# A change to a kernel

A Trainium2 kernel in Tile. Each change is traced through the code before it is run; then its result is given, and at the end why.

## The reference

~~~python
import numpy as np
import jax
import jax.numpy as jnp
def _softmax(x, axis=-1):
    return jax.nn.softmax(x, axis=axis)
def _gelu(x):
    return jax.nn.gelu(x, approximate=True)
def _silu(x):
    return jax.nn.silu(x)
def _sigmoid(x):
    return jax.nn.sigmoid(x)
def _layernorm(x, axis=-1, eps=1e-05):
    m = jnp.mean(x, axis=axis, keepdims=True)
    v = jnp.var(x, axis=axis, keepdims=True)
    return (x - m) / jnp.sqrt(v + eps)
def _scatter_add(tgt, idx, src, axis=0):
    return tgt.at[idx].add(src)
def _segment_sum(src, seg, n):
    return jax.ops.segment_sum(src, seg, n)
kernel_name = 'mk_xattn_seq_d1_seqx_r2_d3dc25'
def setup_inputs(seed: int=0):
    np.random.seed(seed)
    _w = jnp.asarray
    def _rec_inputs():
        import jax
        import jax.numpy as jnp
        _rk = jax.random.key(seed)
        x = -0.0003929 + 0.9999 * jax.random.normal(jax.random.fold_in(_rk, 1), (8, 512, 1024), jnp.float32)
        _lenS = 512 - jax.random.randint(jax.random.fold_in(_rk, 7), (8,), 0, max(1, 512 // 4) + 1, jnp.int32)
        _lenS2 = 512 - jax.random.randint(jax.random.fold_in(_rk, 8), (8,), 0, max(1, 512 // 4) + 1, jnp.int32)
        _ctx_2048P = jax.random.normal(jax.random.fold_in(_rk, 11), (8, 16, 1024), jnp.float32)
        _ctx_2048c = jax.random.dirichlet(jax.random.fold_in(_rk, 511), 0.3 * jnp.ones((16,), jnp.float32), (8, 512))
        _ctx_2048t = jnp.einsum('bsk,bkd->bsd', _ctx_2048c, _ctx_2048P)
        _ctx_2048t = _ctx_2048t * jax.lax.rsqrt(jnp.mean(jnp.square(_ctx_2048t)) + 1e-12) * 0.953939
        ctx_2048 = 2.81802e-05 + 1.00001 * (_ctx_2048t + 0.3 * jax.random.normal(jax.random.fold_in(_rk, 611), (8, 512, 1024), jnp.float32))
        return (x, ctx_2048)
    x, ctx_2048 = _rec_inputs()
    def _L0_xattn_setup():
        import jax, jax.numpy as jnp
        import numpy as np
        B, C1, C2, N = (8, 512, 512, 1024)
        D = C2 // 8
        key = jax.random.key(seed)
        ks = jax.random.split(key, 8)
        s1 = 1.0 / np.sqrt(C1)
        s2 = 1.0 / np.sqrt(C2)
        return {'x1': jax.random.normal(ks[0], (B, C1, N), jnp.float32), 'x2': jax.random.normal(ks[1], (B, C2, N), jnp.float32), 'Wq': jax.random.uniform(ks[2], (D, C1), jnp.float32, -s1, s1), 'bq': jax.random.uniform(ks[3], (D,), jnp.float32, -s1, s1), 'Wk': jax.random.uniform(ks[4], (D, C2), jnp.float32, -s2, s2), 'bk': jax.random.uniform(ks[5], (D,), jnp.float32, -s2, s2), 'Wv': jax.random.uniform(ks[6], (C1, C2), jnp.float32, -s2, s2), 'bv': jax.random.uniform(ks[7], (C1,), jnp.float32, -s2, s2)}
    _L0_xattn_all = _L0_xattn_setup()
    _L0_xattn_in = {k: v for k, v in _L0_xattn_all.items() if k in ('Wq', 'bq', 'Wk', 'bk', 'Wv', 'bv')}
    del _L0_xattn_all
    return {'x': x, 'ctx_2048': ctx_2048, 'L0_xattn_Wq': _L0_xattn_in['Wq'], 'L0_xattn_bq': _L0_xattn_in['bq'], 'L0_xattn_Wk': _L0_xattn_in['Wk'], 'L0_xattn_bk': _L0_xattn_in['bk'], 'L0_xattn_Wv': _L0_xattn_in['Wv'], 'L0_xattn_bv': _L0_xattn_in['bv']}
def reference(x, ctx_2048, L0_xattn_Wq, L0_xattn_bq, L0_xattn_Wk, L0_xattn_bk, L0_xattn_Wv, L0_xattn_bv):
    import jax
    import jax.numpy as jnp
    def _L0_xattn_ref(x1, x2, Wq, bq, Wk, bk, Wv, bv):
        import jax, jax.numpy as jnp
        import numpy as np
        B, C1, C2, N = (8, 512, 512, 1024)
        D = C2 // 8
        q = jnp.einsum('bcn,dc->bnd', x1, Wq) + bq
        k = jnp.einsum('bcn,dc->bdn', x2, Wk) + bk[:, None]
        v = jnp.einsum('bcn,dc->bdn', x2, Wv) + bv[:, None]
        attn = jax.nn.softmax(jnp.einsum('bnd,bdm->bnm', q, k), axis=2)
        attn_out = jnp.einsum('bcm,bnm->bcn', v, attn)
        return attn_out + x1
    x = _L0_xattn_ref(x, ctx_2048, L0_xattn_Wq, L0_xattn_bq, L0_xattn_Wk, L0_xattn_bk, L0_xattn_Wv, L0_xattn_bv)
    return x
_drawn_inputs = setup_inputs
def setup_inputs(seed=0):
    import zlib
    import numpy as np
    out = dict(_drawn_inputs(seed))
    spreads = {}
    factors = {'L0_xattn_bq': 2.746, 'L0_xattn_bk': 8.0}
    for name, (base, spread) in spreads.items():
        noise = np.random.default_rng([zlib.crc32(name.encode()), seed]).standard_normal(out[name].shape)
        drawn = base * np.exp(spread * noise) if base else spread * noise
        out[name] = jnp.asarray(drawn.astype(out[name].dtype))
    for name, factor in factors.items():
        out[name] = (out[name] * factor).astype(out[name].dtype)
    return out
~~~

## The kernel

This version passes the check below. Parts that the changes do not touch are left out, as marked.

~~~python
from contextlib import ExitStack
import concourse.bass as bass
import concourse.tile as tile
from concourse import mybir
from concourse.bass import ts
from concourse.bass_isa import ReduceOp
from concourse._compat import with_exitstack
F32 = mybir.dt.float32
AF = mybir.ActivationFunctionType
ALU = mybir.AluOpType
@with_exitstack
def kernel_body(
    ctx: ExitStack,
    tc: tile.TileContext,
    x1: bass.AP,
    x2: bass.AP,
    x2T: bass.AP,
    wqk: bass.AP,
    bqk: bass.AP,
    wvT: bass.AP,
    bv: bass.AP,
    out: bass.AP,
):
    nc = tc.nc
    P = 128
    B, C, N = x1.shape
    D = wqk.shape[3]
    CT = C // P
    H = 512
    MH = N // P // 2
    WARM = 12
    lo, hi = slice(0, D), slice(D, 2 * D)
    const = ctx.enter_context(tc.tile_pool(name="const", bufs=1))
    sb = ctx.enter_context(tc.tile_pool(name="sb", bufs=1))
    dram = ctx.enter_context(
        tc.tile_pool(name="dram", bufs=2, space=bass.MemoryType.DRAM)
    )
    ps_s = ctx.enter_context(
        tc.tile_pool(name="ps_s", bufs=4, space=bass.MemoryType.PSUM)
    )
    ps_a = ctx.enter_context(
        tc.tile_pool(name="ps_a", bufs=1, space=bass.MemoryType.PSUM)
    )
    wqk_sb = const.tile([P, 2, CT, D], F32, name="wqk_sb")
    bqk_sb = const.tile([P, 2], F32, name="bqk_sb")
    wq_sb, wk_sb = wqk_sb[:, 0], wqk_sb[:, 1]
    bq_sb, bk_sb = bqk_sb[:, 0:1], bqk_sb[:, 1:2]
    bv_sb = const.tile([P, CT], F32, name="bv_sb")
    w = {
        k: const.tile([P, 2, C // 2], F32, name=f"w_{k}")
        for k in ("11", "12", "21", "22", "S1", "S2", "S4")
    }
    def load_values():
        for r in range(2):
            for k in range(2):
                nc.sync.dma_start(w[f"{r + 1}{k + 1}"], wvT[r, k])
    def left_sums(a, *ks):
        for k in ks:
            if k == "S3":
                nc.vector.tensor_tensor(a["21"], a["11"], a["21"], ALU.subtract)
                a["S3"] = a["21"]
            elif k == "S4":
                nc.vector.tensor_tensor(a[k], a["12"], a["S2"], ALU.subtract)
            else:
                x, y = {"S1": ("21", "22"), "S2": ("11", "S1")}[k]
                nc.vector.tensor_tensor(a[k], a[x], a[y], ALU.subtract)
    def value_sums(*ks):
        for k in ks:
            out, x, y, op = {
                "S1": ("S1", "21", "22", ALU.add),
                "S2": ("S2", "S1", "11", ALU.subtract),
                "S3": ("21", "11", "21", ALU.subtract),
                "S4": ("S4", "12", "S2", ALU.subtract),
            }[k]
            nc.vector.tensor_tensor(w[out], w[x], w[y], op)
        w["S3"] = w["21"]
    class Batch:
        def __init__(self, b):
            self.b = b
            self.a, self.e, self.t, self.y, self.o = {}, {}, {}, {}, {}
            self.mx, self.top, self.den, self.few, self.rden, self.row = {}, {}, {}, {}, {}, {}
            self.tmp, self.bank = {}, {}
            self.inner = {}
            self.six = 2 <= b < B - 2
            self.one = b >= 1
            self.three = 1 <= b < B - 1
    def load_x(s, x):
        s.x = sb.tile([P, CT, N], F32, tag="x", name=f"x_{s.b}_{x.tensor.name}")
        for c in range(CT):
            nc.sync.dma_start(s.x[:, c, :], x[s.b, ts(c, P), :])
    def load_a(s, *ks):
        for k in ks:
            s.a[k] = sb.tile(
                [P, MH, C // 2], F32, tag=f"a{k}", name=f"a{k}_{s.b}", bufs=1 + (k[0] == "2")
            )
            nc.sync.dma_start(s.a[k], x2T[s.b, int(k[0]) - 1, int(k[1]) - 1])
    def sum_a(s, *ks):
        for k in ks:
            if k != "S3":
                s.a[k] = sb.tile([P, MH, C // 2], F32, tag=f"a{k}", name=f"a{k}_{s.b}")
        left_sums(s.a, *ks)
    def copied_s4(s):
        s.a["S4"] = sb.tile([P, MH, C // 2], F32, tag="aS4", name=f"aS4_{s.b}")
        nc.scalar.mul(s.a["S4"], s.a["S2"], -1.0)
    def add_s4(s):
        nc.gpsimd.dma_start(s.a["S4"], x2T[s.b, 0, 1], accum_op=ALU.add)
    def begin_s1(s):
        s.a["S1"] = sb.tile([P, MH, C // 2], F32, tag="aS1", name=f"aS1_{s.b}")
        nc.scalar.mul(s.a["S1"], s.a["22"], -1.0)
    def end_s1(s):
        nc.gpsimd.dma_start(s.a["S1"], x2T[s.b, 1, 0], accum_op=ALU.add)
    def negate(s, k):
        if k == "S2":
            s.a[k] = sb.tile([P, MH, C // 2], F32, tag="aS2", name=f"aS2_{s.b}")
        else:
            s.a[k] = s.a["21"]
        nc.scalar.mul(s.a[k], s.a["S1" if k == "S2" else "21"], -1.0)
    def add_11(s, k):
        nc.gpsimd.dma_start(s.a[k], x2T[s.b, 0, 0], accum_op=ALU.add)
    def project(s, nm, w_sb, bank=None):
        if bank:
            ps = ps_a.tile([P, H], F32, tag=bank, name=f"ps_{nm}_{s.b}")
        else:
            ps = ps_s.tile([P, H], F32, tag="s", name=f"ps_{nm}_{s.b}")
# ... lines 125 to 134 left out
    def queries(s, bank=None):
        ps = project(s, "q", wq_sb, bank)
        s.q = sb.tile([P, N], F32, tag="q", name=f"q_{s.b}", bufs=2)
        def evict():
            halves = ((0, lo, hi), (1, hi, lo))
            for h, r, o in halves:
                nc.scalar.activation(
                    s.q[r, ts(h, H)], ps[r, :], AF.Identity, bias=bq_sb[r, :]
                )
            for h, r, o in halves:
                nc.sync.dma_start(s.q[o, ts(h, H)], s.q[r, ts(h, H)])
        return evict
    def keys(s, bank=None):
        ps = project(s, "k", wk_sb, bank)
        s.k = sb.tile([P, H], F32, tag="k", name=f"k_{s.b}")
        nc.scalar.activation(s.k, ps, AF.Identity, bias=bk_sb)
    def scores(s, h, i, bank=None, parts=(slice(0, 512),)):
        if i == 0:
            s.e[h] = sb.tile([P, 2, MH, H], F32, tag=f"e{h}", name=f"e_{s.b}_{h}")
        e = s.e[h]
        name = f"{s.b}_{h}_{i}"
        ps = [
            ps_a.tile([P, H], F32, tag=f"{bank}{g}", name=f"ps_s{bank}{g}_{name}")
            if bank else ps_s.tile([P, H], F32, tag="s", name=f"ps_s{g}_{name}")
            for g in range(2)
        ]
        def score(n):
            for g, r in ((0, lo), (1, hi)):
                nc.tensor.matmul(
                    ps[g][:, n], s.k[r, ts(i, P)], s.q[r, ts(h, H)][:, n], start=True, stop=True
                )
        for n in parts:
            score(n)
        def copy(*halves):
            for g in halves or range(2):
                nc.scalar.copy(e[:, g, i, :], ps[g])
        copy.ps, copy.score = ps, score
        return copy
    def fold(s, h, i, kind, op):
        e = s.e[h]
        if i == 1:
            s.mx[h] = sb.tile([P, 2, H], F32, tag="fold", name=f"{kind}_{s.b}_{h}", bufs=2)
        f = s.mx[h]
        nc.vector.tensor_tensor(f, e[:, :, 0, :] if i == 1 else f, e[:, :, i, :], op)
    def folds(s, h, kind, op, to=MH):
        for i in range(1, to):
            fold(s, h, i, kind, op)
            yield
    def fold_halves(s, h, op):
        f = s.mx[h]
        nc.vector.tensor_tensor(f[:, 0, :], f[:, 0, :], f[:, 1, :], op)
    def highest(s, h, halves=True):
        if halves:
            fold_halves(s, h, ALU.max)
        s.top[h] = sb.tile([P, H], F32, tag="top", name=f"top_{s.b}_{h}", bufs=2)
        nc.gpsimd.partition_all_reduce(s.top[h], s.mx[h][:, 0, :], P, ReduceOp.max)
    def total(s, h):
        fold_halves(s, h, ALU.add)
        reduce_total(s, h)
    def sum_1(s):
        t = s.t["T3"]
        s.mx[1] = sb.tile([P, 2, H], F32, tag="fold", name=f"sum_{s.b}_1", bufs=2)
        nc.vector.tensor_tensor(s.mx[1], t[:, 0:2, :], t[:, 2:4, :], ALU.add)
        fold_halves(s, 1, ALU.add)
    def total_1(s):
        sum_1(s)
        reduce_total(s, 1)
    def reduce_total(s, h):
        s.den[h] = sb.tile([P, H], F32, tag="den", name=f"den_{s.b}_{h}", bufs=2)
        nc.gpsimd.partition_all_reduce(s.den[h], s.mx[h][:, 0, :], P, ReduceOp.add)
        s.few[h] = sb.tile([P, H // P], F32, tag="few", name=f"few_{s.b}_{h}", bufs=2)
        nc.gpsimd.dma_start(
            s.few[h], s.den[h][0:1, :].rearrange("o (p f) -> o p f", p=P)
        )
    def invert(s, h):
        nc.vector.reciprocal(s.few[h], s.few[h])
        s.row[h] = row = dram.tile([1, H], F32, tag="row", name=f"row_{s.b}_{h}")
        nc.gpsimd.dma_start(row.rearrange("o (p f) -> (o p) f", p=P), s.few[h])
    def spread(s, h):
        s.rden[h] = s.den[h]
        nc.gpsimd.dma_start(s.rden[h], s.row[h].broadcast_to([P, H]))
    def shares(s, h):
        invert(s, h)
        spread(s, h)
    def first_exponentials(s, g, i):
        e = s.e[0][:, g, i, :]
        nc.vector.tensor_tensor(e, e, s.top[0], ALU.subtract)
        nc.scalar.activation(e, e, AF.Exp)
    def lower(s, h, i):
        e = s.e[h][:, :, i, :]
        top = s.top[h].unsqueeze(1).to_broadcast([P, 2, H])
        nc.vector.tensor_tensor(e, e, top, ALU.subtract)
    def lowers(s, h, of, to):
        for i in range(of, to):
            lower(s, h, i)
            yield
    def exponential(s, h, i):
        e = s.e[h][:, :, i, :]
        nc.scalar.activation(e, e, AF.Exp)
    def exponentials(s, h, i):
        lower(s, h, i)
        exponential(s, h, i)
    def right_sums(t, k):
        x, y = {"T1": ("12", "11"), "T2": ("T1", "22"), "T3": ("22", "12")}[k]
        nc.vector.tensor_tensor(t[k], t[x], t[y], ALU.subtract if k == "T1" else ALU.add)
    def open_t(s):
        for n in ("T1", "T2"):
            s.t[n] = sb.tile([P, MH, H], F32, tag=f"e{n}", name=f"e{n}_{s.b}")
        e0, e1 = s.e[0], s.e[1]
        s.t |= {"11": e0[:, 0], "12": e1[:, 0], "21": e0[:, 1], "22": e1[:, 1]}
        s.t["T3"] = s.t["12"]
    def copy_t4(s, parts=(0, 2)):
        if parts[0] == 0:
            s.t["T4"] = sb.tile([P, MH, H], F32, tag="eT4", name=f"eT4_{s.b}")
        t4 = s.t["T4"]
        for i in parts:
            nc.scalar.mul(t4[:, i : i + 2, :], s.t["21"][:, i : i + 2, :], -1.0)
    def add_t4(s):
        t4 = s.t["T4"]
        for i in (0, 2):
            nc.gpsimd.dma_start(t4[:, i : i + 2, :], s.t["T2"][:, i : i + 2, :], accum_op=ALU.add)
    def sum_t3(s, i):
        t3 = s.t["T3"][:, i : i + 2, :]
        nc.gpsimd.dma_start(t3, s.t["22"][:, i : i + 2, :], accum_op=ALU.add)
    def copy_u6(s, j):
        if j == 0:
            s.tmp[6] = sb.tile([P, 2, H], F32, tag="u6", name=f"uy6_{s.b}")
        nc.scalar.copy(s.tmp[6][:, j, :], s.bank["a", j])
    def copy_u1(s, j):
        if j == 0:
            s.tmp[1] = sb.tile([P, 2, H], F32, tag="y22" if s.six else "yT1", name=f"uy1_{s.b}")
        nc.scalar.copy(s.tmp[1][:, j, :], s.bank["a", j])
    def sum_e(s, *ks):
        order = [(k, i) for i in (0, 2) for k in ks]
        for k, i in order if s.b == 0 else sorted(order):
            right_sums({n: v[:, i : i + 2, :] for n, v in s.t.items()}, k)
    def half_sums(s, part, *ks):
        for k in ks:
            right_sums({n: v[:, part, :] for n, v in s.t.items()}, k)
    def parts_6(s, k0):
        def part(j, k):
            nc.tensor.matmul(
                s.bank["a", j], s.a["S2"][:, k, ts(j, P)], s.t["T2"][:, k, :], start=False, stop=False, skip_group_check=True
            )
# ... lines 279 to 283 left out
        s.tmp[6] = sb.tile([P, 2, H], F32, tag="u6", name=f"uy6_{s.b}")
# ... lines 285 to 288 left out
    def keys_parts(s):
        ps = ps_s.tile([P, H], F32, tag="s", name=f"ps_k_{s.b}")
        s.k = sb.tile([P, H], F32, tag="k", name=f"k_{s.b}")
        def add(*tiles):
            for c in tiles:
                for h, r in ((0, lo), (1, hi)):
                    nc.tensor.matmul(
                        ps[r, :], wk_sb[:, c, :], s.x[:, c, ts(h, H)], start=(c == 0), stop=(c == CT - 1)
                    )
            if c == CT - 1:
                nc.scalar.activation(s.k, ps, AF.Identity, bias=bk_sb)
        return add
    def sum_y(s, k):
        y = s.y
        if k == "T2":
            for n in ("T1", "T2", "T4"):
                y[n] = sb.tile([P, 2, H], F32, tag=f"y{n}", name=f"y{n}_{s.b}")
            nc.vector.tensor_tensor(y["T2"], y["11"], y["T3"], ALU.add)
        else:
            nc.vector.tensor_tensor(y[k], y["22" if k == "T1" else "21"], y["T2"], ALU.subtract)
    HALVES = left, right = slice(0, H // 2), slice(H // 2, H)
    MULT = {
# ... lines 311 to 318 left out
    def o_bank(s, bank):
        return {"a": "c", "c": "a"}[bank] if s.b == B - 1 else bank
    def multiply(s, stage, i, left, right, n_k, hook=None, rows=range(2)):
# ... lines 322 to 327 left out
        for j in rows:
            if opens:
                s.bank[bank, j] = ps_a.tile(
# ... lines 331 to 342 left out
            if i in (1, 6, 5):
                if j == 0:
                    s.tmp[i] = sb.tile([P, 2, H], F32, tag=f"u{i}", name=f"u{stage}{i}_{s.b}")
# ... lines 346 to 348 left out
    def multiply_o1(s):
        for j in range(2):
            s.bank["p", j] = ps = ps_s.tile([P, H], F32, tag="s", name=f"ps_o1{j}_{s.b}")
            for k in range(2):
                nc.tensor.matmul(
                    ps, w["11"][:, k, ts(j, P)], s.y["11"][:, k, :], start=k == 0, stop=False, skip_group_check=True
                )
            s.bank["a", j] = a = ps_a.tile([P, H], F32, tag=f"a{j}", name=f"ps_oa{j}_{s.b}_1")
            nc.scalar.copy(a, ps)
    LEFT = (
# ... lines 359 to 362 left out
    )
    def weave(*streams):
        streams = list(streams)
        while streams:
            for stream in list(streams):
                if next(stream, "end") == "end":
                    streams.remove(stream)
    def singly(*operations):
        for operation in operations:
            operation()
            yield
    def in_turn(*streams):
        for stream in streams:
            yield from stream
    def left_stream(s, i, x, tag):
        v = {f"{p + 1}{q + 1}": x[:, ts(q, MH // 2), ts(p, P)] for p in range(2) for q in range(2)}
        sums = sb.tile([P, 4, MH // 2, P], F32, tag=tag, name=f"aI{i}_{s.b}")
        s.inner[i] = v
        for z, (k, x, y, op) in enumerate(LEFT):
            v[k] = sums[:, z]
            nc.vector.tensor_tensor(v[k], v[x], v[y], op)
            yield
    def inner_left(s, i, x, tag):
        weave(left_stream(s, i, x, tag))
    def right_stream(s, i, x, *tags):
        half = x.shape[1] // 2
        v = {f"{q + 1}{r + 1}": x[:, ts(q, half), ts(r, H // 2)] for q in range(2) for r in range(2)}
        last = 4 // len(tags)
        shape = [P, last, half, H // 2]
        sums = [sb.tile(shape, F32, tag=t, name=f"eI{i}{t}_{s.b}") for t in tags]
        both, t2, t4 = sums[0][:, 0:2], sums[-1][:, last - 2], sums[-1][:, last - 1]
        part = x.rearrange("p (q k) (r n) -> p q k r n", q=2, r=2)
        nc.vector.tensor_tensor(
            both, part[:, :, :, 1, :], part[:, 0].rearrange("p k r n -> p r k n"), ALU.subtract
        )
        s.inner[i, "t"] = v | {"T1": both[:, 0], "T3": both[:, 1], "T2": t2, "T4": t4}
        yield
        nc.vector.tensor_tensor(t2, both[:, 0], v["22"], ALU.subtract)
        yield
        nc.vector.tensor_tensor(t4, v["21"], t2, ALU.add)
        yield
    def inner_right(s, i, x, *tags):
        weave(right_stream(s, i, x, *tags))
    def inner_product(s, i, z, ps, opens, *copies):
        ka, kb, _, _ = MULT[z]
        n_k = s.inner[i][ka].shape[1]
        for k in range(n_k):
            nc.tensor.matmul(
                ps,
                s.inner[i][ka][:, k, :],
                s.inner[i, "t"][kb][:, k, :],
                start=opens and k == 0,
                stop=z in (2, 3, 4) and k == n_k - 1,
                skip_group_check=True,
            )
        for copy in copies:
            nc.scalar.copy(copy, ps)
    def inner_parts(s, i):
        ks = ("third", "chain") if i in ((1, 6, 7) if s.six else (2, 7)) else ("chain", "third")
        of = {k: ps_s.tile([P, H], F32, tag="s", name=f"ps_i{i}{k}_{s.b}")[:, left] for k in ks}
        return of["chain"], of["third"]
    def left_values(i, k):
        x = w[k]
        inner_w[i] = v = {f"{p + 1}{q + 1}": x[:, q : q + 1, ts(p, P)] for p in range(2) for q in range(2)}
        over = k == "11"
        sums = const.tile([P, 4 - over, 1, P], F32, name=f"w_I{k}")
        for z, (k, x, y, op) in enumerate(LEFT[1:] + LEFT[:1]):
            v[k] = v["21"] if over and z == 3 else sums[:, z]
            nc.vector.tensor_tensor(v[k], v[x], v[y], op)
            yield
    ORDER573 = (
        (5, 0), (5, 1), (7, 1), (7, 7), (3, 7), (3, 1), "hook0", (7, 6), (7, 2), (5, 2), (7, 5), (7, 4),
        (3, 6), (3, 2), (7, 3), "seven", (5, 3), (3, 4), (3, 5), (4, 0), (3, 3), "three", (4, 1), (4, 2), (4, 3),
    )
    def multiply_573(s, hook):
        s.inner["o7"], s.inner["o3"] = inner_w["o7"], inner_w["o3"]
        c = [ps_a.tile([P, H], F32, tag=f"c{j}", name=f"ps_oc{j}_{s.b}_7") for j in range(2)]
        chain, third = inner_parts(s, "o7")
        d = [ps_s.tile([P, H], F32, tag="s", name=f"ps_od{j}_{s.b}_3") for j in range(2)]
        for j in range(2):
            s.bank["c", j], s.bank["d", j] = c[j], d[j]
        v = sb.tile([P, 2, H], F32, tag="aI3", name=f"vo73_{s.b}")[:, 0]
        v7, v3, copy = v[:, left], v[:, right], nc.scalar.copy
        u5 = s.tmp[5] = sb.tile([P, 2, H], F32, tag="u5", name=f"uo5_{s.b}")
        u7 = s.tmp[7] = sb.tile([P, 2, H], F32, tag="r", name=f"uo7_{s.b}")
# ... lines 448 to 464 left out
        def complete(b1, v):
            b = b1.rearrange("p (a n) -> p a n", a=2)
            nc.vector.tensor_tensor(b, b, v.unsqueeze(1).to_broadcast([P, 2, H // 2]), ALU.add)
        for x in ORDER573:
            if x == "seven":
                complete(c[1], v7)
                copy(u7[:, 0, :], c[0])
                yield
            elif x == "three":
                copy(u7[:, 1, :], c[1])
                complete(d[1], v3)
                yield
            elif isinstance(x, str):
                hook(int(x[-1]))
            elif x[0] in (5, 4):
                i, jk = x
                j, k = divmod(jk, 2)
# ... lines 482 to 489 left out
                )
                if i == 5 and k == 1:
                    copy(u5[:, j, :], s.bank[bank, j])
            else:
# ... lines 494 to 498 left out
    def multiply_57(s, hook):
        s.inner["o7"] = inner_w["o7"]
        on, fresh = o_bank(s, "a"), o_bank(s, "c")
        bank = [ps_a.tile([P, H], F32, tag=f"{fresh}{j}", name=f"ps_o{fresh}{j}_{s.b}_7") for j in range(2)]
        s.bank[fresh, 0], s.bank[fresh, 1] = b0, b1 = bank
        chain, third = inner_parts(s, "o7")
        if s.one:
            v = sb.tile([P, H], F32, tag="top", name=f"vo7_{s.b}", bufs=2)[:, left]
        else:
            v = sb.tile([P, 2, H], F32, tag="aI3", name=f"vo7_{s.b}")[:, 0, left]
        s.tmp[5] = sb.tile([P, 2, H], F32, tag="u5", name=f"uo5_{s.b}")
        def plain(i, j, *ks):
            ps, (ka, kb) = s.bank[on, j], (("S1", "T1"), ("S4", "22"))[i == 3]
            for k in ks:
                nc.tensor.matmul(
                    ps,
                    w[ka][:, k, ts(j, P)],
                    s.y[kb][:, k, :],
                    start=False,
                    stop=i == 3 and k == 1,
                    skip_group_check=True,
                )
            if i == 5 and 1 in ks:
                nc.scalar.copy(s.tmp[5][:, j, :], ps)
        plain(5, 0, 0, 1)
        inner_product(s, "o7", 1, chain, True, b0[:, left])
        inner_product(s, "o7", 7, third, True, v)
        hook(0)
        plain(5, 1, 0)
        inner_product(s, "o7", 6, chain, False, b1[:, left])
        hook(1)
        inner_product(s, "o7", 2, b0[:, left], False)
        plain(5, 1, 1)
        inner_product(s, "o7", 5, chain, False, b0[:, right])
        inner_product(s, "o7", 4, b1[:, left], False)
        nc.scalar.copy(b1[:, right], chain)
        plain(3, 0, 0)
        inner_product(s, "o7", 3, b0[:, right], False)
        plain(3, 0, 1)
        plain(3, 1, 0, 1)
        def complete():
            b = b1.rearrange("p (a n) -> p a n", a=2)
            nc.vector.tensor_tensor(b, b, v.unsqueeze(1).to_broadcast([P, 2, H // 2]), ALU.add)
        return complete
    def multiply_seeded(s, i, v_tag, hooks={}, bank=None):
        bank = bank or MULT[i][2]
        def fresh(j):
            s.bank[bank, j] = ps = ps_a.tile(
                [P, H], F32, tag=f"{bank}{j}", name=f"ps_y{bank}{j}_{s.b}_{i}"
            )
            return ps
        b0 = fresh(0)
        chain, third = inner_parts(s, i)
        if v_tag == "top" or s.b == B - 1 and v_tag == "r":
            v = sb.tile([P, H], F32, tag="top", name=f"v{i}_{s.b}", bufs=2)[:, left]
        else:
            v = sb.tile([P, 2, H], F32, tag=v_tag, name=f"v{i}_{s.b}")[:, 0, left]
        seeded = s.six and i == 5
        if seeded:
            nc.scalar.copy(third, s.v6)
        def step(z, ps, opens, out=None, of=None):
            inner_product(s, i, z, ps, opens)
            if out is not None:
                nc.scalar.copy(out, of)
            if z in hooks:
                hooks[z]()
        step(1, chain, True, b0[:, left], chain)
        step(7, third, not seeded, v, third)
        if s.six and i == 6:
            s.v6 = v
        b1 = fresh(1)
        step(6, chain, False, b1[:, left], chain)
        step(2, b0[:, left], False)
        step(5, chain, False, b0[:, right], chain)
        step(4, b1[:, left], False, b1[:, right], chain)
        step(3, b0[:, right], False)
        def complete(b1=b1):
            b = b1.rearrange("p (a n) -> p a n", a=2)
            nc.vector.tensor_tensor(b, b, v.unsqueeze(1).to_broadcast([P, 2, H // 2]), ALU.add)
        return complete
# ... lines 579 to 590 left out
    def multiply_41(s):
        s.inner["o1"] = inner_w["o1"]
        last = s.b == B - 1
        *inner, four0, four1 = (
            ps_s.tile([P, H], F32, tag="s", name=f"ps_i4{k}_{s.b}")
# ... lines 596 to 598 left out
        c, a = (
            [ps_a.tile([P, H], F32, tag=f"{k}{j}", name=f"ps_o{k}{j}_{s.b}_1") for j in range(2)] for k in (to, grow)
# ... lines 601 to 603 left out
        if last:
            v = sb.tile([P, H], F32, tag="top", name=f"v41_{s.b}", bufs=2)
        else:
            v = sb.tile([P, 2, H], F32, tag="r", name=f"v41_{s.b}")[:, 0]
# ... lines 608 to 639 left out
        def complete(b1, v):
            b = b1.rearrange("p (a n) -> p a n", a=2)
            nc.vector.tensor_tensor(b, b, v.unsqueeze(1).to_broadcast([P, 2, H // 2]), ALU.add)
# ... lines 643 to 662 left out
        complete(four1, v4)
    def join_67(s):
        nc.vector.tensor_tensor(s.tmp[6], s.tmp[6], s.tmp[7], ALU.add)
    def copy_7(s, j):
        if j == 0:
            s.tmp[7] = sb.tile([P, 2, H], F32, tag="u1", name=f"uy7_{s.b}")
        nc.scalar.mul(s.tmp[7][:, j, :], s.bank["c", j], -1.0)
    def evict_t3(s):
        s.y["T3"] = y = sb.tile([P, 2, H], F32, tag="y12", name=f"yT3_{s.b}")
        for j in range(2):
            nc.vector.tensor_tensor(
                y[:, j, :], s.tmp[7][:, j, :], s.bank["c", j], ALU.subtract
            )
    def scale_y(s, *ks):
        for k in ks:
            rden = s.rden[k in ("T3", "22")].unsqueeze(1).to_broadcast([P, 2, H])
            nc.vector.tensor_tensor(s.y[k], s.y[k], rden, ALU.mult)
    RESULT = {"11": ("c", 1), "22": ("c", 5), "12": ("a", None), "21": ("c", 6)}
    def evict_y(s, k):
        bank, add = RESULT[k]
        if k == "21" and s.one:
            bank = "four"
        if k == "22":
            bank, add = "a", 6
        s.y[k] = y = sb.tile([P, 2, H], F32, tag=f"y{k}", name=f"y{k}_{s.b}")
        for j in (1, 0) if bank == "four" else range(2):
            if k == "21":
                nc.vector.tensor_tensor(y[:, j, :], s.tmp[add][:, j, :], s.bank[bank, j], ALU.subtract)
            else:
                nc.vector.tensor_tensor(y[:, j, :], s.bank[bank, j], s.tmp[add][:, j, :], ALU.add)
    def block(s, k, x):
        r, h = int(k[0]) - 1, int(k[1]) - 1
        return x[s.b, 2 * r * P : 2 * (r + 1) * P, ts(h, H)].rearrange("(t p) n -> p t n", p=P)
    def add_x1(s, k):
        nc.gpsimd.dma_start(s.tmp[RESULT[k][1]], block(s, k, x1), accum_op=ALU.add)
    def with_x1(s, k, j):
        r, h = int(k[0]) - 1, int(k[1]) - 1
        x = s.x[:, 2 * r + j, ts(h, H)]
        nc.vector.tensor_tensor(x, x, s.tmp[RESULT[k][1]][:, j, :], ALU.add)
    def evict_o(s, k, hook=None):
        bank, add = RESULT[k] if k != "11" else ("c" if s.one else "p", None)
        if bank != "p":
            bank = o_bank(s, bank)
        if s.three and k in ("12", "22"):
            bank, add = ("d", 5) if k == "12" else ("a", 7)
        r, h = int(k[0]) - 1, int(k[1]) - 1
        def bias(j):
            return bv_sb[:, 2 * r + j : 2 * r + j + 1]
        if s.b == B - 1:
            for j in range(2):
                o = s.x[:, 2 * r + j, ts(h, H)]
                nc.vector.scalar_tensor_tensor(o, s.bank[bank, j], bias(j), o, ALU.add, ALU.add)
                nc.sync.dma_start(out[s.b, ts(2 * r + j, P), ts(h, H)], o)
            return
        if add is None:
            o = sb.tile([P, 2, H], F32, tag="u1" if k == "11" else "r", name=f"r{k}_{s.b}")
            for j in range(2):
                nc.scalar.activation(o[:, j, :], s.bank[bank, j], AF.Identity, bias=bias(j))
                if hook:
                    hook(j)
        else:
            u = s.tmp[add]
            o = sb.tile([P, 2, H], F32, tag="y12", name=f"o{k}_{s.b}") if k == "21" else u
            for j in range(2):
                nc.vector.scalar_tensor_tensor(
                    o[:, j, :], s.bank[bank, j], bias(j), u[:, j, :], ALU.add, ALU.add
                )
        def leave():
            if k != "21":
                nc.gpsimd.dma_start(o, block(s, k, x1), accum_op=ALU.add)
            nc.sync.dma_start(block(s, k, out), o)
        if hook is None and k in ("12", "22"):
            return leave
        leave()
    def finish(s):
        bank = o_bank(s, "c")
        tiles = (
            (0, slice(0, H), s.bank[bank, 0], False),
            (1, left, ps_a.tile([P, H], F32, tag=f"{o_bank(s, 'a')}0", name="ps_last1"), True),
            (1, right, ps_s.tile([P, H], F32, tag="s", name="ps_last2"), True),
# ... lines 743 to 760 left out
    def add_tile(s, h, i):
        nc.gpsimd.dma_start(s.mx[h], s.e[h][:, :, i, :], accum_op=ALU.add)
    def copy_first(s, h):
        s.mx[h] = sb.tile([P, 2, H], F32, tag="fold", name=f"sum_{s.b}_{h}", bufs=2)
        nc.scalar.copy(s.mx[h], s.e[h][:, :, 0, :])
    def sums(s, h):
        for i in range(1, MH):
            fold(s, h, i, "sum", ALU.add)
        total(s, h)
    def head_queries(s, x_sb, h, n, bank=None):
        if bank:
            ps = ps_a.tile([P, H], F32, tag=bank, name=f"ps_q_{s.b}_{h}")
        else:
            ps = ps_s.tile([P, H], F32, tag="s", name=f"ps_q_{s.b}_{h}")
        def add(*tiles):
            for c in tiles:
                for r in (lo, hi):
                    nc.tensor.matmul(
                        ps[r, n], wq_sb[:, c, :], x_sb[:, c, ts(h, H)][:, n], start=(c == 0), stop=(c == CT - 1)
                    )
            if c == CT - 1:
                nc.scalar.activation(s.q[:, ts(h, H)][:, n], ps[:, n], AF.Identity, bias=bq_sb)
        return add
    def head_keys(s, n, bank):
        ps = ps_a.tile([P, H], F32, tag=bank, name=f"ps_k{bank}_{s.b}")
        def add(*tiles):
            for c in tiles:
                for h, r in ((0, lo), (1, hi)):
                    nc.tensor.matmul(
                        ps[r, n], wk_sb[:, c, :], s.x[:, c, ts(h, H)][:, n], start=(c == 0), stop=(c == CT - 1)
                    )
            if c == CT - 1:
                nc.scalar.activation(s.k[:, n], ps[:, n], AF.Identity, bias=bk_sb)
        return add
    def head(s):
        s.q = sb.tile([P, N], F32, tag="q", name=f"q_{s.b}", bufs=2)
        s.k = sb.tile([P, H], F32, tag="k", name=f"k_{s.b}")
        x1_sb = sb.tile([P, CT, N], F32, tag="x", name="x1_head")
        x2_sb = sb.tile([P, 2, MH, H], F32, tag="e1", name="x2_head")
# ... lines 800 to 804 left out
        warm = sb.tile([P, P], F32, tag="y22", name="warm")
        nc.vector.memset(warm, 0.0)
        ps = ps_a.tile([P, H], F32, tag="a0", name="ps_warm")
# ... lines 808 to 830 left out
        s.mx[0] = f = sb.tile([P, 2, H], F32, tag="fold", name=f"max_{s.b}_0", bufs=2)
# ... lines 832 to 867 left out
    def head_second(s, n):
        scores(s, 1, 3)()
        fold(s, 1, 2, "max", ALU.max)
        value_sums("S1", "S2")
        fold(s, 1, 3, "max", ALU.max)
        queries(n)()
        load_x(n, x2)
        highest(s, 1)
        sum_a(s, "S2")
        for i in range(MH - 1):
            exponentials(s, 1, i)
    def scores_and(n, h, i_bank, bank, project):
        for i in range(MH):
            scores(n, h, i, bank if i == i_bank else None)()
        return project()
    def nothing():
        pass
    def period(s, n, nn, nnn):
        late = s.b >= 1
        five = late and n is not None
        def first(i, rows=range(2)):
            multiply(s, "y", i, s.a, s.t, MH, rows=rows)
        def second(i):
            if i == 1:
                multiply_o1(s)
            else:
                multiply(s, "o", i, w, s.y, 2)
        def next_queries():
            evict = queries(nn, "c0")
            load_x(nn, x2)
            if late:
                return evict
            evict()
        def next_keys():
            keys(nn)
            if nnn:
                load_x(nnn, x1)
        def scores_0():
            then = scores_and(n, 0, 1, "c", next_queries if nn else nothing)
            if s.six:
                copy_u6(s, 0)
                copy_u6(s, 1)
                nc.gpsimd.dma_start(s.tmp[6], s.tmp[1], accum_op=ALU.add)
                add_t4(s)
                weave(folds(n, 0, "max", ALU.max), right_stream(s, 7, s.t["T3"], "yT1", "yT2"))
                highest(n, 0)
            elif s.b:
                weave(folds(n, 0, "max", ALU.max), right_stream(s, 7, s.t["T3"], "yT1", "yT2"))
                highest(n, 0)
            return then
        def add_exponential(i):
            exponential(n, 0, i)
            add_tile(n, 0, i)
        def while_11(j):
            if not five:
                if j:
                    early_s2()
            elif j == 0 and nn:
                add_exponential(3)
        def while_57(j):
            if nn:
                exponential(n, 1, j)
            elif j == 0:
                add_exponential(3)
            else:
                exponential(n, 1, 0)
        def early_s2():
            negate(n, "S2")
            add_11(n, "S2")
        def first_sum():
            copy_first(n, 0)
            add_tile(n, 0, 1)
        if not s.t:
            open_t(s)
        if s.b == 0:
            multiply(s, "y", 1, s.a, s.t, MH, hook=lambda: negate(s, "S3"))
            add_11(s, "S3")
            head_second(s, n)
            half_sums(s, slice(0, 1), "T1", "T2")
            half_sums(s, slice(1, 2), "T1", "T2")
            exponentials(s, 1, MH - 1)
            half_sums(s, slice(2, 3), "T1", "T2")
            copied_s4(s)
            add_s4(s)
            copy_t4(s)
            half_sums(s, slice(3, 4), "T1", "T2")
            fold(s, 0, 3, "sum", ALU.add)
            load_a(n, "11")
            weave(left_stream(s, 5, s.a["S1"], "i2"))
            first(2)
            total(s, 0)
            evict_y(s, "11")
            more_keys = keys_parts(n)
            more_keys(0, 1)
# ... lines 962 to 993 left out
        else:
# ... lines 995 to 1031 left out
            if early or n is None:
                invert(s, 0)
            if n is None:
                spread(s, 0)
            if s.six:
                multiply_seeded(s, 6, "top", {6: lambda: copy_t4(s, (0,)), 4: lambda: copy_t4(s, (2,))})
            else:
# ... lines 1039 to 1042 left out
            if n:
                weave(left_stream(s, 7, s.a["S3"], "yT4"))
            if s.six:
                weave(*sums_5)
            else:
                if n:
                    sum_a(s, "S4")
                if s.b == 1:
                    total_1(s)
            if n:
                evict_q = scores_0()
                spread(s, 0)
            if n is None:
                weave(right_stream(s, 7, s.t["T3"], "yT1", "yT2"), left_stream(s, 3, s.a["S4"], "aI3"))
            complete_5 = multiply_seeded(
                s, 5, "r" if s.six else "top", {6: evict_q} if five and nn else {}, "a"
            )
            complete_5()
            if s.b > 1:
                shares(s, 1)
            if n is None:
                for leave in s.leave:
                    leave()
            if n:
                sums_3 = right_stream(s, 3, s.t["22"], "eT1")
                next(sums_3)
                if s.b == 1:
                    shares(s, 1)
                weave(left_stream(s, 3, s.a["S4"], "aI3"), sums_3)
                lower(n, 0, 0)
            else:
                inner_right(s, 3, s.t["22"], "eT1")
            complete_7 = multiply_seeded(s, 7, "y12")
            complete_7()
            hooks = {7: lambda: copy_7(s, 1)}
            if n:
                hooks |= {6: lambda: exponential(n, 0, 0), 4: lambda: exponential(n, 0, 1)}
            copy_7(s, 0)
            if n:
                lower(n, 0, 1)
            if n and nn is None:
                scale_y(s, "11")
                inner_right(s, "o1", s.y["11"], "i2")
            complete_3 = multiply_seeded(s, 3, "r", hooks, "c")
            if n is None:
                scale_y(s, "11")
                inner_right(s, "o1", s.y["11"], "i2")
            join_67(s)
            evict_y(s, "22")
            if n is None:
                inner_right(s, 4, s.t["T4"], "eT2")
            sums_4 = (left_stream(s, 4, s.a["22"], "a12"), right_stream(s, 4, s.t["T4"], "eT2"))
            if n:
                weave(*sums_4)
            complete_3()
            evict_t3(s)
        if n:
            if s.b:
                load_a(n, "11")
            if nn is None:
                load_x(n, x1)
            if nn:
                scores_and(n, 1, 2, "a", nothing)
            else:
# ... lines 1107 to 1112 left out
            if s.b == 0:
                exponential(n, 0, 0)
            elif nn:
                first_sum()
            if nn:
                begin_s1(n)
                end_s1(n)
                next_keys()
        if five and nn is None:
            scale_y(s, "T3")
            fold(n, 1, 1, "max", ALU.max)
            sum_y(s, "T2")
            fold(n, 1, 2, "max", ALU.max)
        elif five:
            scale_y(s, "11")
            weave(
                right_stream(s, "o1", s.y["11"], "i2"),
                in_turn(singly(lambda: scale_y(s, "T3")), folds(n, 1, "max", ALU.max, 2)),
            )
            sum_y(s, "T2")
            fold(n, 1, 2, "max", ALU.max)
            scale_y(s, "22")
        else:
            if late:
                scale_y(s, "T3", "22")
            sum_y(s, "T2")
            if s.b == 0:
                sum_y(s, "T1")
        hooks = {}
        if s.b == 0:
            hooks = {6: lambda: exponential(n, 0, 1), 4: lambda: copy_first(n, 0)}
        if five:
            fold(n, 1, 3, "max", ALU.max)
            products = multiply_41(s)
            next(products)
            highest(n, 1)
            next(products, None)
            if nn is None:
                first_sum()
                begin_s1(n)
                end_s1(n)
        elif late:
            weave(multiply_41(s))
        else:
            multiply_seeded(s, 4, "r", hooks)()
        if n:
            load_a(n, "12")
        if nn:
            load_a(nn, "21", "22")
        evict_y(s, "21")
        scale_y(s, "21")
        if n is None:
            sum_y(s, "T1")
        if five:
            if nn is None:
                scale_y(s, "22")
            sum_y(s, "T1")
            weave(
                in_turn(lowers(n, 0, 2, MH), lowers(n, 1, 0, 2)),
                in_turn(right_stream(s, "o7", s.y["T3"], "eT1"), right_stream(s, "o3", s.y["22"], "eT2")),
            )
        if s.b == 0:
            add_tile(n, 0, 1)
            sum_y(s, "T4")
        if n is None:
            sum_y(s, "T4")
            inner_right(s, "o7", s.y["T3"], "eT1")
        if s.b == 0:
            second(1)
        if s.b == 0:
            exponentials(n, 0, 2)
            exponentials(n, 0, 3)
            add_tile(n, 0, 2)
            weave(folds(n, 1, "max", ALU.max))
            highest(n, 1)
            value_sums("S3", "S4")
            weave(left_values("o7", "21"))
        second(6)
        if five:
            add_exponential(2)
        if s.b == 0:
            add_tile(n, 0, 3)
# ... lines 1195 to 1199 left out
        if s.b == 0:
            lower(n, 1, 0)
            lower(n, 1, 1)
        second(2)
        evict_o(s, "11", while_11 if n else None)
        if n:
            if five:
                sums_1 = left_stream(n, 1, n.a["11"], "i2")
                next(sums_1)
                weave(sums_1, singly(lambda: lower(n, 1, 2), lambda: sum_y(s, "T4")))
        if late:
            if s.three:
                parts = multiply_573(s, while_57)
                next(parts)
            else:
                complete_7 = multiply_57(s, lambda j: None)
            if five:
                while_57(1)
                if nn is None:
                    exponential(n, 1, 1)
                exponential(n, 1, 2)
                early_s2()
        else:
            second(5)
        if s.b == 0:
            exponential(n, 1, 0)
            exponential(n, 1, 1)
        if s.b == 0:
            exponentials(n, 1, 2)
        if n is None:
            for k in ("21", "22"):
                for j in range(2):
                    with_x1(s, k, j)
        if s.three:
            next(parts)
        elif late:
            complete_7()
        else:
            second(7)
        leave = evict_o(s, "22")
        if five:
            exponentials(n, 1, 3)
        if five:
            open_t(n)
            if nn:
                sum_e(n, "T1")
                sum_t3(n, 0)
                sum_t3(n, 2)
        if five:
            leave()
        if s.b == 0:
            exponentials(n, 1, 3)
            inner_left(n, 1, n.a["11"], "i2")
        if n:
            weave(
                in_turn(
                    right_stream(n, 1, n.e[0][:, 0], "yT1", "yT2"), right_stream(n, 2, n.e[0][:, 1], "eT4")
                ),
                left_stream(n, 2, n.a["12"], "aI3" if n.six else "aS4"),
            )
            if s.b == 0:
                second(3)
            last = evict_o(s, "12")
            if five:
                negate(n, "S3")
                add_11(n, "S3")
            n.leave = [last] if five else [leave, last]
            if s.three:
                next(parts, None)
            else:
                second(4)
            total(n, 0)
            evict_o(s, "21")
        else:
            evict_o(s, "12")
            finish(s)
    inner_w = {}
# ... lines 1277 to 1281 left out
_OUT = (8, 512, 1024)
def kernel(x, ctx_2048, L0_xattn_Wq, L0_xattn_bq, L0_xattn_Wk, L0_xattn_bk, L0_xattn_Wv, L0_xattn_bv):
# ... lines 1284 to 1298 left out
    for name, a in laid.items():
        a = _np.ascontiguousarray(a)
        arrays[f"in_{name}_dram"] = a
        args.append(nc.dram_tensor(f"in_{name}_dram", a.shape, mybir.dt.from_np(a.dtype), kind="ExternalInput").ap())
    args.append(nc.dram_tensor("out_0_dram", _OUT, F32, kind="ExternalOutput").ap())
# ... lines 1304 to 1308 left out
~~~

## The check

Each version is built for the chip and then run in the instruction-level simulator with its race detector on. The run must end, and the outputs must be finite and agree with the reference within bounds. A version can fail by a data race, a semaphore race, a deadlock, NaN or inf, wrong values, a read of memory that it has not written, or a refusal by the build. The simulator fills memory that was never written with NaN and refuses most reads of bytes that still belong to an earlier tile. Tile gives a tile its slot at its first write; tiles of one tag take their slots in the order in which the code first writes them, while other ready work may be reordered; a deadlock over slots is found when the kernel is built.

## Change 1, to the kernel above

~~~diff
--- before.py
+++ after.py
@@ -431,8 +431,8 @@
             nc.vector.tensor_tensor(v[k], v[x], v[y], op)
             yield
     ORDER573 = (
-        (5, 0), (5, 1), (7, 1), (7, 7), (3, 7), (3, 1), "hook0", (7, 6), (7, 2), (5, 2), (7, 5), (7, 4),
-        (3, 6), (3, 2), (7, 3), "seven", (5, 3), (3, 4), (3, 5), (4, 0), (3, 3), "three", (4, 1), (4, 2), (4, 3),
+        (5, 0), "hook0", (5, 1), (7, 1), (7, 7), (3, 7), (3, 1), "hook1", (7, 6), (7, 2), (5, 2), (7, 5), (3, 6),
+        (3, 2), (7, 4), (5, 3), "hook2", (7, 3), "seven", (3, 4), (3, 5), (4, 0), (3, 3), "three", (4, 1), (4, 2), (4, 3),
     )
     def multiply_573(s, hook):
         s.inner["o7"], s.inner["o3"] = inner_w["o7"], inner_w["o3"]
@@ -441,7 +441,7 @@
         d = [ps_s.tile([P, H], F32, tag="s", name=f"ps_od{j}_{s.b}_3") for j in range(2)]
         for j in range(2):
             s.bank["c", j], s.bank["d", j] = c[j], d[j]
-        v = sb.tile([P, 2, H], F32, tag="aI3", name=f"vo73_{s.b}")[:, 0]
+        v = sb.tile([P, 2, H], F32, tag="y21", name=f"vo73_{s.b}")[:, 0]
         v7, v3, copy = v[:, left], v[:, right], nc.scalar.copy
         u5 = s.tmp[5] = sb.tile([P, 2, H], F32, tag="u5", name=f"uo5_{s.b}")
         u7 = s.tmp[7] = sb.tile([P, 2, H], F32, tag="r", name=f"uo7_{s.b}")
@@ -472,6 +472,7 @@
                 yield
             elif x == "three":
                 copy(u7[:, 1, :], c[1])
+                yield
                 complete(d[1], v3)
                 yield
             elif isinstance(x, str):
@@ -924,13 +925,10 @@
                     early_s2()
             elif j == 0 and nn:
                 add_exponential(3)
-        def while_57(j):
-            if nn:
-                exponential(n, 1, j)
-            elif j == 0:
+        def while_573(j):
+            exponential(n, 1, j + (nn is None))
+            if nn is None and j == 0:
                 add_exponential(3)
-            else:
-                exponential(n, 1, 0)
         def early_s2():
             negate(n, "S2")
             add_11(n, "S2")
@@ -1057,6 +1055,8 @@
             complete_5 = multiply_seeded(
                 s, 5, "r" if s.six else "top", {6: evict_q} if five and nn else {}, "a"
             )
+            if s.six:
+                inner_left(s, 3, s.a["S4"], "y21")
             complete_5()
             if s.b > 1:
                 shares(s, 1)
@@ -1064,12 +1064,13 @@
                 for leave in s.leave:
                     leave()
             if n:
-                sums_3 = right_stream(s, 3, s.t["22"], "eT1")
-                next(sums_3)
                 if s.b == 1:
                     shares(s, 1)
-                weave(left_stream(s, 3, s.a["S4"], "aI3"), sums_3)
-                lower(n, 0, 0)
+                inner_right(s, 3, s.t["22"], "eT1")
+                if not s.six:
+                    inner_left(s, 3, s.a["S4"], "aI3")
+                for i in range(3):
+                    lower(n, 0, i)
             else:
                 inner_right(s, 3, s.t["22"], "eT1")
             complete_7 = multiply_seeded(s, 7, "y12")
@@ -1079,7 +1080,7 @@
                 hooks |= {6: lambda: exponential(n, 0, 0), 4: lambda: exponential(n, 0, 1)}
             copy_7(s, 0)
             if n:
-                lower(n, 0, 1)
+                lower(n, 0, 3)
             if n and nn is None:
                 scale_y(s, "11")
                 inner_right(s, "o1", s.y["11"], "i2")
@@ -1146,6 +1147,7 @@
             products = multiply_41(s)
             next(products)
             highest(n, 1)
+            inner_right(s, "o7", s.y["T3"], "eT1")
             next(products, None)
             if nn is None:
                 first_sum()
@@ -1168,8 +1170,8 @@
                 scale_y(s, "22")
             sum_y(s, "T1")
             weave(
-                in_turn(lowers(n, 0, 2, MH), lowers(n, 1, 0, 2)),
-                in_turn(right_stream(s, "o7", s.y["T3"], "eT1"), right_stream(s, "o3", s.y["22"], "eT2")),
+                lowers(n, 1, 0, 2),
+                right_stream(s, "o3", s.y["22"], "eT2"),
             )
         if s.b == 0:
             add_tile(n, 0, 1)
@@ -1209,16 +1211,10 @@
                 weave(sums_1, singly(lambda: lower(n, 1, 2), lambda: sum_y(s, "T4")))
         if late:
             if s.three:
-                parts = multiply_573(s, while_57)
+                parts = multiply_573(s, while_573)
                 next(parts)
             else:
                 complete_7 = multiply_57(s, lambda j: None)
-            if five:
-                while_57(1)
-                if nn is None:
-                    exponential(n, 1, 1)
-                exponential(n, 1, 2)
-                early_s2()
         else:
             second(5)
         if s.b == 0:
@@ -1231,20 +1227,19 @@
                 for j in range(2):
                     with_x1(s, k, j)
         if s.three:
+            lower(n, 1, 3)
             next(parts)
-        elif late:
-            complete_7()
-        else:
-            second(7)
-        leave = evict_o(s, "22")
-        if five:
-            exponentials(n, 1, 3)
+            leave = evict_o(s, "22")
+            exponential(n, 1, 3)
+            early_s2()
+        else:
+            if late:
+                complete_7()
+            else:
+                second(7)
+            leave = evict_o(s, "22")
         if five:
             open_t(n)
-            if nn:
-                sum_e(n, "T1")
-                sum_t3(n, 0)
-                sum_t3(n, 2)
         if five:
             leave()
         if s.b == 0:
@@ -1259,6 +1254,8 @@
             )
             if s.b == 0:
                 second(3)
+            if s.three:
+                next(parts)
             last = evict_o(s, "12")
             if five:
                 negate(n, "S3")
@@ -1268,6 +1265,10 @@
                 next(parts, None)
             else:
                 second(4)
+            if five and nn:
+                sum_e(n, "T1")
+                sum_t3(n, 0)
+                sum_t3(n, 2)
             total(n, 0)
             evict_o(s, "21")
         else:
~~~

### Trace

1. Hunks in order.
- ORDER573 is reordered, with hooks 0, 1, 2; it touches PSUM banks a, c, d, chain and third.
- `vo73` moves from tag "aI3" to tag "y21" (pool `sb`, bufs=1).
- An extra `yield` in "three", before `complete(d[1], v3)`.
- `while_573` replaces `while_57`: Exp on `n.e[1]`, index `j + (nn is None)`.
- For `s.six`, `inner_left(s, 3, ..., "y21")` runs before `complete_5()`.
- `inner_right(s, 3, ..., "eT1")`, "aI3" only if not six, `lower(n, 0, 0..2)`.
- `lower(n, 0, 1)` becomes `lower(n, 0, 3)`.
- `inner_right(s, "o7", s.y["T3"], "eT1")` moves inside `multiply_41`'s run.
- The weave loses `lowers(n, 0, 2, MH)` and the o7 stream.
- The `while_57` tail and its `early_s2()` are removed.
- For `s.three`: `lower(n, 1, 3)`, resume, `evict_o "22"`, Exp 3, `early_s2()`; `sum_e`/`sum_t3` removed.
- `next(parts)` before `evict_o(s, "12")`.
- `sum_e`/`sum_t3` reappear after the last resume.

2. Constants. B=8, H=512, MH=1024/128/2=4. `three` and `five` hold for b=1..6, `six` for b=2..5, and `nn is None` within `five` only at b=6.

3. Who holds tag "y21" when `vo73` is first written? `evict_y` allocates `sb.tile([P, 2, H], F32, tag=f"y{k}", ...)`, so `s.y["21"]` is on "y21", one slot. Order for b=2..5, among the printed lines: `aI3_b` (new), `y21_b`, `vo73_b`, `aI3_{b+1}`. For b=1 and b=6, among the printed lines: `y21_b`, then `vo73_b`. Sizes: the sums tile [P, 4, 2, 128] fp32 is 4096 B per partition and [P, 2, 512] is 4096 B, so the tag does not grow.

4. First handover, `aI3_b` to `y21_b`. The sums are last read by `multiply_seeded(s, 3, "r", hooks, "c")`, which is issued before `evict_y(s, "21")` and needs nothing from it. Handover from `vo73_{b-1}`: `v7` and `v3` are last read by the two `complete` calls, both in period b-1. Neither forms a cycle. `s.a["S4"]` is written for six batches in lines left out (995 to 1031); the old code read it a few lines later with no writer printed in between.

5. Second handover, `y21_b` to `vo73_b`. `vo73_b` gets the slot only after every reader of `y21_b` has finished. The printed readers are `scale_y(s, "21")` and `sum_y(s, "T4")`: `y[k], y["22" if k == "T1" else "21"], y["T2"]`, which the code issues in the `sums_1` weave before `multiply_573`. The remaining reader is a matmul. MULT is left out, but the printed names fix the scheme: `multiply_o1` uses `w["11"]` with `y["11"]`; `plain` pairs ("S1","T1") for 5 and ("S4","22") for 3; o7 pairs S3 with T3; stage y pairs `s.a["22"]` with `T4` for 4, and for product 2 `left_stream(n, 2, n.a["12"], ...)` with `n.e[0][:, 1]`, which is `t["21"]`. So stage o reads `y["21"]` in product 2, at `second(2)`, before `evict_o(s, "11")` and before `multiply_573`. Product 4 reads `T4`, on tag "yT4". All readers of `y21_b` precede the first write of `vo73_b`, and `o21` uses tag "y12". The handover closes.

6. Exp and lower counts for `n.e[0]`. Lowers 0, 1, 2 come before `multiply_seeded(s, 7)`, lower 3 after it; the later `lowers(n, 0, 2, MH)` is gone. Each index is lowered once. `s.top[0]` comes from `highest(n, 0)` in `scores_0()`, earlier. Exp 0 and 1 are hooks of product 3, Exp 2 is `add_exponential(2)`, Exp 3 is `while_11(0)` with nn, or `while_573(0)` at b=6. The else branch excludes b=0, and `if n` covers b=1..6, the same set as `five`.

7. `n.e[1]`. Lowers: 0, 1 in the weave, 2 in the `sums_1` weave, 3 by the new `lower(n, 1, 3)`. With nn (b=1..5) the hooks give Exp 0, 1, 2 and the new line gives Exp 3. At b=6 the hooks give `j + 1` = 1, 2, 3, with "hook2" now standing before "seven", so it runs inside the first `next(parts)`.

8. Follow b=6, index 0. The old code at b=6: hook0 ran `add_exponential(3)`; `while_57(1)` ran `exponential(n, 1, 0)`; then `exponential(n, 1, 1)`, `exponential(n, 1, 2)` and `exponentials(n, 1, 3)`. All four indices were covered by printed lines, once each, so no left-out line (1107 to 1112, 1195 to 1199) can already apply Exp to index 0 in the passing version, and the diff adds none. After the change `e[1][:, :, 0, :]` of batch 7 is lowered and never exponentiated.

9. Follow b=6, index 3. Sequence: hook2 applies Exp to the raw scores; `lower(n, 1, 3)` subtracts `top`; `exponential(n, 1, 3)` applies Exp again. The value is exp(exp(s) − top). Tile orders these in-place accesses, so no race. fp32 exp overflows above about 88.7, which needs exp(s) > 88.7 + top.

10. Size of s. Wq entries have variance 1/(3·512), x has unit variance, so q has variance 1/3; bq adds (2.746²)/1536 ≈ 0.005. k has variance about 1/3, and bk adds 64/1536 ≈ 0.04. The score over D=64 has variance about 64·0.338·0.375 ≈ 8.1, standard deviation about 2.85, with no scaling in the reference. `top` is around 9 to 11, so overflow needs s > ln(99) ≈ 4.6, about 1.6 deviations, some 5% of 256×512 elements. The Trainium skill's page "ScalarE activation tables: per-element evaluation and per-set limits" gives a saturation segment above a threshold without stating its value for Exp; in fp32 the true result is beyond range and becomes inf. These values are `t["12"]`/`t["22"]` of batch 7; T1, T2, T3 mix them with subtraction, the denominator becomes inf, its reciprocal 0, and inf·0 or inf−inf gives NaN in `out[7]`.

11. Could a build fault come first? Tag "eT1": `eI3eT1_b`, `eIo7eT1_b`, then `eT1_{b+1}` from `open_t`. The o7 tile's first write now follows product 3, its predecessor's last reader, and `y["T3"]` is scaled earlier in both branches (`scale_y(s, "T3")`). `eT1_{b+1}` is written by the moved `sum_e`, after all o7 products. No cycle among the printed lines.

12. Moved `sum_t3`. `sum_e(n, "T1")` reads `t["12"]` before `sum_t3` accumulates into it, same relative order. The right streams between read only `e[0]`. `early_s2()` writes "aS2" later; its readers are in the next period.

13. Yields. The generator now has three: "seven", two in "three". Calls: first to "seven", second to after `copy(u7[:, 1, :], c[1])`, so `evict_o "22"` finds `tmp[7]` whole; third runs `complete(d[1], v3)` before `evict_o "12"` reads bank d; `next(parts, None)` finishes product 4. No StopIteration.

14. ORDER573. Per product the order is kept: 7 runs 1, 7, 6, 2, 5, 4, 3; 3 runs 7, 1, 6, 2, 4, 5, 3; 5 runs 0..3 before (4, 0). Only (7,4) slides behind (3,6), (3,2), and (5,3) ahead of (7,3). The bank table and copies (448 to 464, 482 to 489, 494 to 498) are left out.

15. Weighing. The tag moves and yields close on printed lines; a slot deadlock or a fault in the left-out table remains possible but unshown. The fault of steps 8 to 10 holds on every schedule: index 0 lacks Exp, which alone would give wrong values, and index 3 gets Exp twice, overflowing at these score sizes. The overflow is met during the run, before any comparison, so the forecast is inf and NaN in batch 7.

Verdict before the run: it produces NaN or inf (chance of passing: 2 in 100).

### Result

The version produced NaN or inf.

~~~text
NonfiniteError: dt.float32@e_7_1_3808_set+1536:[[4096, 128], [2048, 2], [1, 512]]_acted has 6549 nonfinite elements, 4.996490478515625%
~~~

## Trying a fix

Steps 7 to 9 found this. The message names `e_7_1`, batch 7, and offset 1536 is 3·512, index 3; 6549 elements, 4.996 percent, match step 10's some 5 percent. `exponential(n, 1, j + (nn is None))` must use `j`: that supplies index 0 and leaves 3 to the printed pair.

~~~diff
--- before.py
+++ after.py
@@ -927,5 +927,5 @@
                 add_exponential(3)
         def while_573(j):
-            exponential(n, 1, j + (nn is None))
+            exponential(n, 1, j)
             if nn is None and j == 0:
                 add_exponential(3)
~~~

At b=6 the hooks now apply Exp to indices 0, 1 and 2, each lowered before `multiply_573`, and `exponential(n, 1, 3)` follows `lower(n, 1, 3)`. Batches 1 to 5 are unchanged, and no tile, slot or byte is added. The build already succeeded and the run reached period 6, so the tag moves held up to there. What remains is a value fault, or a race that the stop hid in the last two periods, which seems unlikely. Chance of passing: 90 in 100.

The patched version passed the check.

The pass confirms that the Exp index at b=6 was what stopped the run and that change 1, with that line mended, passes the check; the patched version was not run on a chip. The patch cures the fault and gives up nothing: no order is added, and every moved hook, tag and yield stays. `add_exponential(3)` in `while_573` is right as it stands, since `while_11` skips it when `nn` is None. No hunk was tested alone.

## Why change 1 failed

The rule comes from the code: each index of `n.e[1]` is lowered once by `n.top[1]`, then exponentiated once. Before the change, the case `nn is None` ran `exponential(n, 1, 0)`, 1 and 2 after the lowers of those indices, and index 3 went only through `exponentials(n, 1, 3)`, which subtracts first. Tile orders the in-place accesses as the code writes them, so it cannot mend a wrong index. A chip would be harmed too, since batch 7's softmax is wrong by arithmetic; whether it shows inf there is not run.

The trace in hindsight. Steps 8 and 9 decided it, and step 10's estimate of the share held. The stop came at an Exp output, so step 10's path to NaN in `out[7]` and the wrong values of index 0 alone were not run. At least three details of the trace are wrong, without bearing on the cause. Step 3 ends its order for b=2..5 with `aI3_{b+1}`, but at b=5 the next batch is not six, so the next tile on "y21" is not `aI3_6`. Step 10 says that T3 mixes by subtraction, but `right_sums` makes T3 by adding "22" and "12". Step 11 lets the moved `sum_e` write `eT1_{b+1}` for every batch, but at b=6 `nn` is None and that call does not run. Step 5 inferred MULT from printed names, step 4 placed the writer of `s.a["S4"]` in left-out lines, and step 14 rested on the left-out bank table. The build succeeded, which settles the slot deadlock doubts of steps 4, 5 and 11. The patched version keeps `vo73` on "y21", the new ORDER573, the extra `yield` and the moved `sum_t3`, and its pass bears out steps 5, 12, 13 and 14 as far as the check reaches, for these hunks together.

To carry over. When hooks that apply an in-place Exp are renumbered or moved, list for every batch case, the `nn is None` one included, which indices get the subtraction of `top` and which get Exp: each once, subtraction first.
